# Startup phase reworked: weight and x^T feed batching, PSUM banks for the bias products, and timing of the small constant loads

A Trainium2 kernel in raw Bass for eight cores, reviewed for correctness before it was run.

## The reference

~~~python
import numpy as np
import jax
import jax.numpy as jnp
def _softmax(x, axis=-1):
    return jax.nn.softmax(x, axis=axis)
def _gelu(x):
    return jax.nn.gelu(x, approximate=True)
def _silu(x):
    return jax.nn.silu(x)
def _sigmoid(x):
    return jax.nn.sigmoid(x)
def _layernorm(x, axis=-1, eps=1e-5):
    m = jnp.mean(x, axis=axis, keepdims=True)
    v = jnp.var(x, axis=axis, keepdims=True)
    return (x - m) / jnp.sqrt(v + eps)
def _scatter_add(tgt, idx, src, axis=0):
    return tgt.at[idx].add(src)
def _segment_sum(src, seg, n):
    return jax.ops.segment_sum(src, seg, n)
kernel_name = 'mk_seq_postln_d1_jaxref_1024_c2f0b5'
def setup_inputs(seed: int = 0):
    np.random.seed(seed)
    _w = jnp.asarray
    def _L0_attn_setup():
        import jax, jax.numpy as jnp
        import numpy as np
        import math
        D = 1024
        key = jax.random.key(seed)
        ks = jax.random.split(key, 5)
        B, S = (4, 2048)
        scale = 1.0 / math.sqrt(D)
        x = jax.random.normal(ks[0], (B, S, D), dtype=jnp.float32)
        W_qkv = jax.random.normal(ks[1], (D, 3 * D), dtype=jnp.float32) * scale
        b_qkv = jax.random.normal(ks[2], (3 * D,), dtype=jnp.float32) * 0.01
        W_out = jax.random.normal(ks[3], (D, D), dtype=jnp.float32) * scale
        b_out = jax.random.normal(ks[4], (D,), dtype=jnp.float32) * 0.01
        return {'x': x, 'W_qkv': W_qkv, 'b_qkv': b_qkv, 'W_out': W_out, 'b_out': b_out}
    _L0_attn_in = _L0_attn_setup()
    def _L0_ffn_setup():
        import jax, jax.numpy as jnp
        import numpy as np
        DM, NE, ES, ESZ = (1024, 16, 4, 64)
        BATCH, SEQ = (8, 2048)
        key = jax.random.key(seed)
        k = jax.random.split(key, 5)
        scale = 0.02
        return {'x': jax.random.normal(k[0], (BATCH, SEQ, DM), dtype=jnp.float32), 'controller': jax.random.normal(k[1], (DM, NE, ES), dtype=jnp.float32) * scale, 'f1': jax.random.normal(k[2], (DM, NE, ES, ESZ), dtype=jnp.float32) * scale, 'f2': jax.random.normal(k[3], (NE, ES, ESZ, DM), dtype=jnp.float32) * scale, 'bias': jax.random.normal(k[4], (NE, ES, ESZ), dtype=jnp.float32) * scale}
    _L0_ffn_in = _L0_ffn_setup()
    _d = {
        "L0_attn_x": _L0_attn_in["x"],
        "L0_attn_W_qkv": _L0_attn_in["W_qkv"],
        "L0_attn_b_qkv": _L0_attn_in["b_qkv"],
        "L0_attn_W_out": _L0_attn_in["W_out"],
        "L0_attn_b_out": _L0_attn_in["b_out"],
        "L0_ffn_controller": _L0_ffn_in["controller"],
        "L0_ffn_f1": _L0_ffn_in["f1"],
        "L0_ffn_f2": _L0_ffn_in["f2"],
        "L0_ffn_bias": _L0_ffn_in["bias"],
    }
    _x0 = _d["L0_attn_x"]
    _d["L0_attn_x"] = jax.random.normal(jax.random.fold_in(jax.random.key(seed), 1), (8, 4096, 1024), dtype=_x0.dtype)
    del _x0
    return _d
def reference(L0_attn_x, L0_attn_W_qkv, L0_attn_b_qkv, L0_attn_W_out, L0_attn_b_out, L0_ffn_controller, L0_ffn_f1, L0_ffn_f2, L0_ffn_bias):
    def _L0_attn_ref(x, W_qkv, b_qkv, W_out, b_out):
        import jax, jax.numpy as jnp
        import numpy as np
        import math
        D = 1024
        qkv = x @ W_qkv + b_qkv
        q, k, v = jnp.split(qkv, 3, axis=-1)
        inv_sqrt_d = 1.0 / math.sqrt(D)
        scores = jnp.einsum('bqd,bkd->bqk', q, k) * inv_sqrt_d
        attn = jax.nn.softmax(scores, axis=-1)
        ctx = jnp.einsum('bqk,bkd->bqd', attn, v)
        return ctx @ W_out + b_out
    def _L0_ffn_ref(x, controller, f1, f2, bias):
        import jax, jax.numpy as jnp
        import numpy as np
        DM, NE, ES, ESZ = (1024, 16, 4, 64)
        BATCH, SEQ = (8, 2048)
        ne = controller.shape[1]
        d = x.shape[-1]
        grouped = x.reshape(x.shape[:-2] + (-1, ne, d))
        logits = jnp.einsum('...btd,des->...btes', grouped, controller)
        tie = jnp.linspace(0.0, 1e-06, ne, dtype=logits.dtype).reshape(ne, 1, 1)
        logits = logits + tie
        perm = (logits == jnp.max(logits, axis=-3, keepdims=True)).astype(x.dtype)
        sel = jnp.einsum('...btd,...btes->...besd', grouped, perm)
        inner = jax.nn.relu(jnp.einsum('...besd,desf->...besf', sel, f1) + bias)
        inter = jnp.einsum('...besf,esfd->...besd', inner, f2)
        out = jnp.einsum('...besd,...btes->...btd', inter, perm)
        return out.reshape(x.shape)
    x = L0_attn_x
    x = _layernorm(x + _L0_attn_ref(x, L0_attn_W_qkv, L0_attn_b_qkv, L0_attn_W_out, L0_attn_b_out), axis=-1)
    x = _layernorm(x + _L0_ffn_ref(x, L0_ffn_controller, L0_ffn_f1, L0_ffn_f2, L0_ffn_bias), axis=-1)
    return x
~~~

## The kernel before

This version passed the check below.

Parts that the change does not touch are left out, as marked.

~~~python
import numpy as np
import ml_dtypes
from contextlib import ExitStack
import concourse.bass as bass
import concourse.mybir as mybir
from concourse.bass_utils import run_bass_kernel_spmd
F32 = mybir.dt.float32
BF16 = mybir.dt.bfloat16
AF = mybir.ActivationFunctionType
ALU = mybir.AluOpType
AX = mybir.AxisListType
S = 4096
D = 1024
NC = 8
ES = 64
FW = 64
G = S // 16
NT = S // 128
NH = 2 * NT
SCALE = 1.0 / 32.0
class Line:
    def __init__(self, sem):
        self.sem = sem
        self.n = 0
        self.ops = []
        self.passed = {}
    def wait(self, *tokens):
        for t in tokens:
            if t is not None and t[1] > self.passed.get(t[0], 0):
                self.passed[t[0]] = t[1]
                self.ops.append(("wait", t[0], t[1]))
    def do(self, fn):
        self.ops.append(("do", fn, None))
    def mark(self, fn):
        self.n += 1
        self.ops.append(("mark", fn, self.sem))
        return (self.sem, self.n)
def build_nc():
    nc = bass.Bass("TRN2", target_bir_lowering=False)
    def din(name, shape, dt=F32):
        return nc.dram_tensor(name, shape, dt, kind="ExternalInput").ap()
    x_d = din("x", [S, D])
    xt_d = din("xt", [D, S])
    wqt_d = din("wqt", [D, D])
    wkt_d = din("wkt", [D, D])
    wvt_d = din("wvt", [D, D])
    wo_d = din("wo", [D, D])
    bcol_d = din("bcol", [128, 24])
    bout_d = din("bout_t", [128, D])
    ctrl_d = din("ctrl", [128, NC * 128])
    f1_d = din("f1", [32 * 128, 1024])
    f2_d = din("f2", [ES * FW, D])
    fbias_d = din("fbias_t", [128, 32])
    tie_d = din("tie", [128, 136])
    glmask_d = din("glmask", [128, 8])
    ident_d = din("ident", [128, 128], BF16)
    y_d = nc.dram_tensor("y", [S, D], F32, kind="ExternalOutput").ap()
    hsp_d = nc.dram_tensor("hsp", [S, D], BF16, kind="Internal").ap()
    f1b_d = nc.dram_tensor("f1b", [32 * 128, 1024], BF16, kind="Internal").ap()
    f2b_d = nc.dram_tensor("f2b", [ES * FW, D], BF16, kind="Internal").ap()
    stack = ExitStack()
    def sb(name, shape, dt):
        return stack.enter_context(nc.sbuf_tensor(name, shape, dt))
    A = sb("arenaA", [128, 32768], BF16)
    B = sb("xT", [128, 32768], BF16)
    V = sb("vw", [128, 32768], BF16)
    WC = sb("wcrow", [128, 1024], F32)
    PC = sb("permC", [128, S], BF16)
    CB = sb("ctrlb", [128, NC * 128], BF16)
    IDT = sb("identb", [128, 128], BF16)
    FBT = sb("fbias", [128, 32], F32)
    GLM = sb("glm", [128, 8], F32)
    BC = sb("bcols", [128, 24], F32)
    BCB = sb("bcolsb", [128, 24], BF16)
    UB = sb("ubias", [128, 8], F32)
    SM = sb("small", [128, 64], F32)
    BN = sb("bnbuf", [128, 160], F32)
    PS = stack.enter_context(nc.psum_tensor("ps", [128, 4096], F32))
    def bank(i):
        return PS[:, i * 512:(i + 1) * 512]
    WV, WO, W2, AM = 0, 8192, 16384, 24576
    QP, P, PT, XR, HB, HT, RT = 0, 4096, 6144, 10240, 16384, 18432, 20480
    XRF = A[:, XR:XR + 6144].bitcast(F32)
    LGF = A[:, RT:RT + 544].bitcast(F32)
    LG = LGF[:, 0:128]
    TIE = LGF[:, 128:256]
    PEN = LGF[:, 256:264]
    GMX = LGF[:, 264:272]
    SCR = A[:, RT + 544:RT + 1568]
    PTM = A[:, 22528:24576]
    WQ, WK, STG = 0, 8192, 16384
    STF = V[:, STG:STG + 16384].bitcast(F32)
    CO = PC[:, 0:2048].bitcast(F32)
    BO = PC[:, 2048:4096].bitcast(F32)
    EPS = SM[:, 0:1]
    T, VE, C, GP, SP = Line("sT"), Line("sV"), Line("sC"), Line("sG"), Line("sS")
    chans = {}
    def dma(q, chan, dst, src, **kw):
        chans[chan] = chans.get(chan, 0) + 16
        q.ops.append(("dma", lambda e, d=dst, s=src, k=kw: e.dma_start(d, s, **k), chan))
        return (chan, chans[chan])
    def mm(out, lhsT, rhs, first, last, mark=False, **kw):
        fn = lambda e, o=out, l=lhsT, r=rhs, a=first, z=last, k=kw: e.matmul(o, l, r, start=a, stop=z, **k)
        if mark:
            return T.mark(fn)
        T.do(fn)
    def tpose(out, src, ident):
        return T.mark(lambda e, o=out, s=src, i=ident: e.transpose(o, s, i))
    def act(out, src, func, **kw):
        return C.mark(lambda e, o=out, s=src, f=func, k=kw: e.activation(o, s, f, **k))
    def ve(method, *a, **kw):
        return VE.mark(lambda e, m=method, a=a, k=kw: m(e, *a, **k))
    copy = lambda e, *a, **k: e.tensor_copy(*a, **k)
    tt = lambda e, *a, **k: e.tensor_tensor(*a, **k)
    ts = lambda e, *a, **k: e.tensor_scalar(*a, **k)
    stt = lambda e, *a, **k: e.scalar_tensor_tensor(*a, **k)
    rmax = lambda e, *a, **k: e.reduce_max(*a, **k)
    recip = lambda e, *a, **k: e.reciprocal(*a, **k)
    bns = lambda e, *a, **k: e.bn_stats(*a, **k)
    bna = lambda e, *a, **k: e.bn_aggr(*a, **k)
    mset = lambda e, *a, **k: e.memset(*a, **k)
    d_bc = dma(C, "bc", BC[:], bcol_d)
    t_eps = ve(mset, EPS, 1e-5)
    C.wait(t_eps)
    act(SM[:, 1:2], EPS, AF.Identity)
    VE.wait(d_bc)
    t_bcb = ve(copy, BCB[:], BC[:])
    def rows(src, d, col, width, dst):
        return (src[d * 128:(d + 1) * 128, col:col + width], dst)
    def halves(src, k, half, at, arena):
        return (src[k * 256:(k + 1) * 256, half * 512:half * 512 + 512].rearrange("(t p) c -> p t c", p=128),
                arena[:, at + k * 2048:at + (k + 1) * 2048].rearrange("p (t c) -> p t c", t=2)[:, :, half * 512:half * 512 + 512])
    feeds = []
    for right, left, r_at, l_at, arena in ((wkt_d, wqt_d, WK, WQ, V), (wo_d, wvt_d, WO, WV, A)):
        for k in range(4):
            for d in (2 * k, 2 * k + 1):
                feeds.append(rows(right, d, 0, 1024, arena[:, r_at + d * 1024:r_at + (d + 1) * 1024]))
            feeds.append(halves(left, k, 0, l_at, arena))
        for k in range(4):
            feeds.append(halves(left, k, 1, l_at, arena))
    for b in range(4):
        for c in range(NC):
            feeds.append(rows(xt_d, c, b * 1024, 1024, B[:, c * S + b * 1024:c * S + (b + 1) * 1024]))
    fed = [None] * len(feeds)
    def feed(j):
        src, dst = feeds[j]
        slot = STF[:, (j % 8) * 1024:(j % 8 + 1) * 1024]
        if len(dst.shape) == 3:
            slot = slot.rearrange("p (t c) -> p t c", t=2)
        if j >= 8:
            SP.wait(fed[j - 8])
        landed = dma(SP, "st%d" % (j % 8), slot, src)
        if j % 2 == 0:
            VE.wait(landed)
            fed[j] = ve(copy, dst, slot)
        else:
            C.wait(landed)
            fed[j] = act(dst, slot, AF.Identity)
    bank_free = [None] * 8
    def product(dst, left, right, first_feed, part):
        for d in range(NC):
            T.wait(fed[first_feed + d // 2 * 3 + d % 2], fed[first_feed + (12 + d // 2 if part else d // 2 * 3 + 2)])
            for r in range(4):
                for h in range(2):
                    bk = r * 2 + h
                    if d == 0:
                        T.wait(bank_free[bk])
                    row = part * 4 + r
                    done = mm(bank(bk), left(d)[:, row * 128:(row + 1) * 128],
                              right(d)[:, h * 512:(h + 1) * 512], d == 0, d == NC - 1, mark=True)
                    if d == NC - 1:
                        out = A[:, dst + row * 1024 + h * 512:dst + row * 1024 + (h + 1) * 512]
                        yield bk, done, out
    def evacuate(triples):
        toks = []
        for n, (bk, done, out) in enumerate(triples):
            if n % 2 == 0:
                VE.wait(done)
                bank_free[bk] = ve(copy, out, bank(bk))
            else:
                C.wait(done)
                bank_free[bk] = act(out, bank(bk), AF.Identity)
            toks.append(bank_free[bk])
        return toks
    wk = lambda d: V[:, WK + d * 1024:WK + (d + 1) * 1024]
    wq = lambda d: V[:, WQ + d * 1024:WQ + (d + 1) * 1024]
    wv = lambda d: A[:, WV + d * 1024:WV + (d + 1) * 1024]
    wo = lambda d: A[:, WO + d * 1024:WO + (d + 1) * 1024]
    def feed_to(n):
        while fed_n[0] < n:
            feed(fed_n[0])
            fed_n[0] += 1
    fed_n = [0]
    feed_to(15)
    am_done = evacuate(list(product(AM, wq, wk, 0, 0)))
    feed_to(23)
    am_done += evacuate(list(product(AM, wq, wk, 0, 1)))
    feed_to(27)
    T.wait(t_bcb, bank_free[0], bank_free[1], bank_free[2])
    for m in range(NC):
        for d in range(NC):
            t_u = mm(bank(0)[:, m:m + 1], wk(d)[:, m * 128:(m + 1) * 128], BCB[:, d:d + 1],
                     d == 0, d == NC - 1, mark=(d == NC - 1))
    for h in range(2):
        for d in range(NC):
            t_wc = mm(bank(1 + h), BCB[:, 8 + d:9 + d].broadcast_to([128, 128]),
                      wq(d)[:, h * 512:(h + 1) * 512], d == 0, d == NC - 1, mark=(d == NC - 1))
    VE.wait(t_u)
    t_ub = ve(copy, UB[:], bank(0)[:, 0:8])
    VE.wait(t_wc)
    t_wcs = ve(copy, WC[:], PS[:, 512:3 * 512])
    bank_free[0], bank_free[1], bank_free[2] = t_ub, t_wcs, t_wcs
    feed_to(35)
    GP.wait(fed[30])
    d_bo = dma(GP, "bo", BO, bout_d)
    d_cb = dma(GP, "cb", CB[:], ctrl_d)
    d_id = dma(GP, "id", IDT[:], ident_d)
    d_fb = dma(GP, "fb", FBT[:], fbias_d)
    d_gl = dma(GP, "gl", GLM[:], glmask_d)
    w2_done = evacuate(list(product(W2, wv, wo, 16, 0)))
    feed_to(42)
    w2_done += evacuate(list(product(W2, wv, wo, 16, 1)))
    T.wait(bank_free[0], bank_free[1])
    for h in range(2):
        for d in range(NC):
            t_co = mm(bank(h), BCB[:, 16 + d:17 + d].broadcast_to([128, 128]),
                      wo(d)[:, h * 512:(h + 1) * 512], d == 0, d == NC - 1, mark=(d == NC - 1))
    VE.wait(t_co, d_bo)
    t_co2 = ve(tt, CO, PS[:, 0:1024], BO, ALU.add)
    bank_free[0], bank_free[1] = t_co2, t_co2
    def values(t, bank_of):
        if t % 8 == 0:
            b = t // 8
            T.wait(*[fed[32 + b * 8 + c] for c in range(NC)])
        if t < 12:
            feed_to(min(42 + 2 * (t + 1), 64))
        if t == 16:
            VE.wait(*fed)
        for h in range(2):
            bk = bank_of(h)
            T.wait(bank_free[bk])
            for c in range(NC):
                done = mm(bank(bk), B[:, c * S + t * 128:c * S + (t + 1) * 128],
                          A[:, W2 + c * 1024 + h * 512:W2 + c * 1024 + (h + 1) * 512],
                          c == 0, c == NC - 1, mark=(c == NC - 1))
            VE.wait(done, t_co2)
            bank_free[bk] = ve(tt, V[:, t * 1024 + h * 512:t * 1024 + (h + 1) * 512],
                               bank(bk), CO[:, h * 512:(h + 1) * 512], ALU.add)
        return bank_free[bk], done
    T.wait(*w2_done)
    for t in range(NT - 2):
        values(t, lambda h: (t * 2 + h + 2) % 8)
    cast_tok = [None, None]
    casts = [0]
    def cast_piece(n):
        if n < 32:
            cast_tok[0] = dma(GP, "fc1", f1b_d[n * 128:(n + 1) * 128, :], f1_d[n * 128:(n + 1) * 128, :])
        else:
            m = n - 32
            cast_tok[1] = dma(GP, "fc2", f2b_d[m * 128:(m + 1) * 128, :], f2_d[m * 128:(m + 1) * 128, :])
    XV = lambda i: XRF[:, (i % 3) * 1024:(i % 3 + 1) * 1024]
    HV = lambda i: A[:, HB + (i % 2) * 1024:HB + (i % 2 + 1) * 1024]
    HTV = lambda i: A[:, HT + (i % 2) * 1024:HT + (i % 2 + 1) * 1024]
    def sm(i, k, n=1):
        o = 4 + (i % 2) * 28 + k
        return SM[:, o:o + n]
    x_land = [None] * NT
    xr_free = [None] * NT
    c_tok = [None] * NT
    mx_tok = {}
    nb_tok = {}
    ex_tok = {}
    pt_tok = {}
    ct_tok = {}
    fac_tok = [None] * NT
    w_tok = [None] * NT
    m1_tok = [None] * NT
    m2_tok = [None] * NT
    agg_tok = [None] * NT
    rs_tok = [None] * NT
    h_tok = [None] * NT
    ht_tok = [None] * NT
    hst_tok = [None] * NT
    lgm_tok = [None] * NT
    lg_tok = [None] * NT
    prm_tok = [None] * NT
    ptr_tok = [None] * NT
    ptm_tok = [None] * NT
    d_tie = [None]
    def load_x(i):
        if i < NT:
            SP.wait(xr_free[i - 3] if i >= 3 else t_co)
            x_land[i] = dma(SP, "xr%d" % (i % 3), XV(i), x_d[i * 128:(i + 1) * 128, :])
    q_done = [None]
    def q_block(b):
        for m in range(NC):
            bk = m % 4
            T.wait(bank_free[bk])
            for c in range(NC):
                done = mm(bank(bk), A[:, AM + c * 1024 + m * 128:AM + c * 1024 + (m + 1) * 128],
                          B[:, c * S + b * 512:c * S + (b + 1) * 512], c == 0, c == NC - 1, mark=(c == NC - 1))
            q_done[0] = done
            C.wait(done)
            bank_free[bk] = act(A[:, QP + m * 512:QP + (m + 1) * 512], bank(bk), AF.Identity, bias=UB[:, m:m + 1])
        return bank_free[3]
    def scores(n):
        i, h = n // 2, n % 2
        for kb in range(4):
            T.wait(bank_free[kb])
            for c in range(NC):
                done = mm(bank(kb), A[:, QP + c * 512 + (i % 4) * 128:QP + c * 512 + (i % 4 + 1) * 128],
                          B[:, c * S + h * 2048 + kb * 512:c * S + h * 2048 + (kb + 1) * 512],
                          c == 0, c == NC - 1, mark=(c == NC - 1))
            mx_tok[n, kb] = done
    def maximum(n, kb):
        VE.wait(mx_tok[n, kb])
        mx_tok[n, kb] = ve(rmax, sm(n // 2, kb), bank(kb), AX.X)
    def row_const(i):
        VE.wait(x_land[i], t_wcs, c_tok[i - 1] if i >= 1 else None)
        c_tok[i] = ve(stt, SCR if i else A[:, PT + 2048:PT + 3072], XV(i), 1.0, WC[:], ALU.mult, ALU.mult, accum_out=sm(i, 5))
    def half_bias(n):
        i, h = n // 2, n % 2
        VE.wait(mx_tok[n, 3], ex_tok.get((n - 1, 1)))
        t = ve(rmax, sm(i, 4), sm(i, 0, 4), AX.X)
        VE.wait(t)
        t = ve(tt, sm(i, 6 + h), sm(i, 4), sm(i, 5), ALU.add)
        VE.wait(t)
        nb_tok[n] = ve(ts, sm(i, 8), sm(i, 6 + h), sm(i, 5), -SCALE, ALU.subtract, ALU.mult)
    def exponent(n):
        i, h = n // 2, n % 2
        C.wait(nb_tok[n])
        for p in range(2):
            C.wait(pt_tok.get((n - 1, p)))
            ex_tok[n, p] = act(A[:, P + p * 1024:P + (p + 1) * 1024], PS[:, p * 1024:(p + 1) * 1024], AF.Exp,
                               bias=sm(i, 8), scale=SCALE, accum_out=sm(i, 10 + 2 * h + p))
            bank_free[2 * p] = bank_free[2 * p + 1] = ex_tok[n, p]
    def turn(n):
        for p in range(2):
            SP.wait(ex_tok[n, p], ct_tok.get(n - 2))
            dst = A[:, PT + (n % 2) * 2048 + p * 1024:PT + (n % 2) * 2048 + (p + 1) * 1024].rearrange(
                "p (c r) -> p c r", c=8)
            pt_tok[n, p] = dma(SP, "pt%d" % ((n % 2) * 2 + p), dst, A[:, P + p * 1024:P + (p + 1) * 1024],
                               transpose=True)
    def context(n):
        i, h = n // 2, n % 2
        if n == 0:
            T.wait(t_co_used)
        for kt in range(16):
            if kt % 8 == 0:
                T.wait(pt_tok[n, kt // 8])
            for v in range(2):
                bk = 4 + 2 * h + v
                if kt == 0:
                    T.wait(bank_free[bk])
                done = mm(bank(bk), A[:, PT + (n % 2) * 2048 + kt * 128:PT + (n % 2) * 2048 + (kt + 1) * 128],
                          V[:, (h * 16 + kt) * 1024 + v * 512:(h * 16 + kt) * 1024 + (v + 1) * 512],
                          kt == 0, kt == 15, mark=(kt == 15))
        ct_tok[n] = done
    def weights_of(i):
        VE.wait(nb_tok[2 * i], nb_tok[2 * i + 1])
        t = ve(tt, sm(i, 14), sm(i, 6), sm(i, 7), ALU.max)
        VE.wait(t)
        t = ve(ts, sm(i, 15), sm(i, 14), -SCALE, None, ALU.mult)
        C.wait(t)
        t = act(sm(i, 16, 2), sm(i, 6, 2), AF.Exp, bias=sm(i, 15), scale=SCALE)
        VE.wait(t, ex_tok[2 * i + 1, 1])
        t = ve(tt, sm(i, 18, 2), sm(i, 10, 4).rearrange("p (h t) -> p h t", t=2)[:, :, 0],
               sm(i, 10, 4).rearrange("p (h t) -> p h t", t=2)[:, :, 1], ALU.add)
        VE.wait(t)
        t = ve(tt, sm(i, 18, 2), sm(i, 18, 2), sm(i, 16, 2), ALU.mult)
        VE.wait(t)
        t = ve(tt, sm(i, 20), sm(i, 18), sm(i, 19), ALU.add)
        VE.wait(t)
        t = ve(recip, sm(i, 21), sm(i, 20))
        VE.wait(t)
        w_tok[i] = ve(ts, sm(i, 22, 2), sm(i, 16, 2), sm(i, 21), None, ALU.mult)
    def merge1(i):
        VE.wait(ct_tok[2 * i], w_tok[i], x_land[i])
        m1_tok[i] = ve(stt, XV(i), PS[:, 4 * 512:6 * 512], sm(i, 22), XV(i), ALU.mult, ALU.add)
        bank_free[4] = bank_free[5] = m1_tok[i]
    def merge2(i):
        VE.wait(ct_tok[2 * i + 1], m1_tok[i])
        m2_tok[i] = ve(stt, XV(i), PS[:, 6 * 512:8 * 512], sm(i, 23), XV(i), ALU.mult, ALU.add)
        bank_free[6] = bank_free[7] = m2_tok[i]
    def stats(i):
        VE.wait(m2_tok[i])
        o = (i % 2) * 16
        ve(bns, BN[:, o:o + 6], XV(i)[:, 0:512])
        t = ve(bns, BN[:, o + 6:o + 12], XV(i)[:, 512:1024])
        VE.wait(t)
        agg_tok[i] = ve(bna, BN[:, o + 12:o + 14], BN[:, o:o + 12])
    def rstd(i):
        o = (i % 2) * 16
        C.wait(agg_tok[i], t_eps)
        t = act(BN[:, o + 14:o + 15], BN[:, o + 13:o + 14], AF.Ln, bias=EPS)
        C.wait(t)
        rs_tok[i] = act(BN[:, o + 14:o + 15], BN[:, o + 14:o + 15], AF.Exp, scale=-0.5)
    def normal(i):
        o = (i % 2) * 16
        VE.wait(rs_tok[i], hst_tok[i - 2] if i >= 2 else None, ht_tok[i - 2] if i >= 2 else None)
        h_tok[i] = ve(ts, HV(i), XV(i), BN[:, o + 12:o + 13], BN[:, o + 14:o + 15], ALU.subtract, ALU.mult)
        xr_free[i] = h_tok[i]
    def store_h(i):
        GP.wait(h_tok[i])
        hst_tok[i] = dma(GP, "h%d" % (i % 2), hsp_d[i * 128:(i + 1) * 128, :], HV(i))
        SP.wait(h_tok[i], lgm_tok[i - 2] if i >= 2 else None)
        ht_tok[i] = dma(SP, "ht%d" % (i % 2), HTV(i).rearrange("p (c r) -> p c r", c=8), HV(i), transpose=True)
    def chosen_bank(i):
        return (3, 3) if i == NT - 1 else (6, 4)
    def logits(i):
        bk = chosen_bank(i)[0]
        T.wait(ht_tok[i], bank_free[bk], d_cb)
        for c in range(NC):
            done = mm(bank(bk)[:, 0:128], CB[:, c * 128:(c + 1) * 128], HTV(i)[:, c * 128:(c + 1) * 128],
                      c == 0, c == NC - 1, mark=(c == NC - 1))
        lgm_tok[i] = done
    def choose(i):
        bk = chosen_bank(i)[0]
        VE.wait(lgm_tok[i], d_tie[0])
        t = ve(tt, LG, bank(bk)[:, 0:128], TIE, ALU.add)
        bank_free[bk] = t
        VE.wait(t)
        l3 = LG.rearrange("p (g t) -> p g t", t=16)
        t = ve(rmax, GMX, l3, AX.X)
        VE.wait(t)
        t = ve(tt, GMX, GMX, PEN, ALU.add)
        VE.wait(t, t_co_used)
        prm_tok[i] = ve(tt, PC[:, i * 128:(i + 1) * 128].rearrange("p (g t) -> p g t", t=16), l3,
                        GMX.unsqueeze(2).broadcast_to([128, 8, 16]), ALU.is_equal)
    def turn_perm(i):
        bk = chosen_bank(i)[1]
        T.wait(prm_tok[i], bank_free[bk], d_id)
        ptr_tok[i] = tpose(bank(bk)[:, 0:64].bitcast(BF16), PC[:, i * 128:(i + 1) * 128], IDT[:])
    def keep_perm(i):
        VE.wait(ptr_tok[i])
        bk = chosen_bank(i)[1]
        v = bank(bk)[:, 0:64].bitcast(BF16).rearrange("p (q g e) -> p q e g", q=2, g=2)
        ptm_tok[i] = ve(rmax, PTM[:, i * 64:(i + 1) * 64].rearrange("p (q e) -> p q e", q=2), v, AX.X)
        bank_free[bk] = ptm_tok[i]
    SEL, INN, PB, F1S = 0, 8192, (24576, 16384), 28672
    INP, YS = (0, 16384), 24576
    YF = A[:, YS:YS + 8192].bitcast(F32)
    ST, MV, RS, SH = 32, 128, 144, 152
    hl_tok = {}
    pb_tok = {}
    g_tok = {}
    sel_tok = {}
    f1_ld = [None] * 32
    f1_tok = {}
    f2_ld = []
    in_tok = {}
    s_tok = {}
    inp_tok = {}
# ... lines 454 to 463 left out
    def load_h(k, lo, hi, half):
        SP.wait(mx_tok[NH - 1, 3], pt_tok[NH - 1, 0], pt_tok[NH - 1, 1], *[hst_tok[t] for t in range(lo, hi)])
        cols = slice(half * 512, half * 512 + 512)
        tok = dma(SP, "hl%d" % (k + 10 * half),
                  B[:, lo * 1024:hi * 1024].rearrange("p (t d) -> p t d", d=1024)[:, :, cols],
                  hsp_d[lo * 128:hi * 128, :].rearrange("(t p) d -> p t d", p=128)[:, :, cols])
# ... lines 470 to 472 left out
    def choices(ec, b):
        GP.wait(*[ptm_tok[t] for t in range(b * 8, b * 8 + 8)])
        GP.wait(d_gl, am_free[0])
        if ec == 1:
            GP.wait(hst_tok[NT - 1], hst_tok[NT - 2], ht_tok[NT - 1], ht_tok[NT - 2], lgm_tok[NT - 1])
        if ec >= 2:
            GP.wait(g_tok[(ec - 2) * 8 + 7, 2 * b + 1])
        o = PB[ec % 2] + b * 1024
        dst = A[:, o:o + 1024].rearrange("p (t g e i) -> p t g e i", t=8, g=2, e=16)
        src = PTM[:, b * 512:(b + 1) * 512].rearrange("p (t e) -> p t e", t=8)[:, :, ec * 16:(ec + 1) * 16]
        for g in range(2):
            pb_tok[ec, b] = GP.mark(lambda e, d=dst[:, :, g], s=src, g=g: e.tensor_tensor(
                d, s.unsqueeze(3).broadcast_to([128, 8, 16, 4]),
                GLM[:, g * 4:(g + 1) * 4].unsqueeze(1).unsqueeze(1).broadcast_to([128, 8, 16, 4]), ALU.mult))
    def gather(u, b, q):
        ec, c = u // 8, u % 8
        bk = b % 4 if u >= 3 or b >= 6 else b % 3
        T.wait(bank_free[bk], pb_tok[ec, b // 2])
        for k in range(4):
            t = b * 4 + k
            T.wait(hl_tok[t, c // 4])
            o = PB[ec % 2] + t * 128
            done = mm(bank(bk)[:, k * 128:(k + 1) * 128],
                      B[:, t * 1024 + c * 128:t * 1024 + (c + 1) * 128], A[:, o:o + 128],
                      k == 0, k == 3, mark=(k == 3))
        g_tok[u, b] = done
        src = bank(bk).rearrange("p (t x i) -> p x t i", t=4, i=4)
        o = SEL + (u % 2) * 4096
        dst = A[:, o:o + 4096].rearrange("p (x b t i) -> p x b t i", x=32, b=8, i=4)[:, :, b]
# ... lines 502 to 504 left out
        else:
            tok = ve(copy, dst, src)
        bank_free[bk] = tok
        sel_tok[u, b] = tok
    def load_f1(u):
        SP.wait(am_free[0], cast_tok[0], f1_tok.get((u - 4, True)))
        o = F1S + (u % 4) * 1024
        f1_ld[u] = dma(SP, "f1%d" % (u % 4), A[:, o:o + 1024], f1b_d[u * 128:(u + 1) * 128, :])
    def product1(u, parts=(0, 1)):
        ec, c = u // 8, u % 8
# ... lines 515 to 518 left out
        for pl in range(8):
            if c == 0 and pl % 2 == 0:
                T.wait(bank_free[4 + pl // 2])
            out = PS[:, 2048 + pl * 256:2048 + (pl + 1) * 256].rearrange("p (g n) -> p g n", g=2)
            for r in range(2):
                pos = 4 * (pl // 2) + 2 * r + pl % 2
                done = mm(out[64 * r:64 * r + 64, :, lo:hi], A[:, o + (pl * 2 + r) * 64:o + (pl * 2 + r + 1) * 64],
                          sel[:, :, pos, lo:hi], c == 0 and pl % 2 == 0 and lo == 0, c == 7 and pl % 2 == 1,
                          mark=(pl == 7 and r == 1))
        for k in parts:
            f1_tok[u, k == 1] = done
    def rectify(ec):
        for pl in range(8):
            pr = ec * 8 + pl
            q = C if (pl // 2) % 2 == 0 else VE
            q.wait(f1_tok[ec * 8 + 7, True], d_fb)
            src = PS[:, 2048 + pl * 256:2048 + (pl + 1) * 256].rearrange("p (g b i) -> p g b i", g=2, b=4)
            dst = A[:, INN:INN + 8192].rearrange("p (b r g i) -> p r g b i", b=4, r=32, g=2)[:, pr]
            if q is C:
                tok = act(dst, src, AF.Relu, bias=FBT[:, pr:pr + 1])
            else:
                tok = ve(ts, dst, src, FBT[:, pr:pr + 1], 0.0, ALU.add, ALU.max)
            in_tok[pr] = tok
            bank_free[4 + pl // 2] = tok
    def load_f2(k):
        SP.wait(ct_tok[NH - 1], cast_tok[1])
        f2_ld.append(dma(SP, "f2%d" % k, V[:, k * 4096:(k + 1) * 4096].rearrange("p (r d) -> p r d", d=1024),
                         f2b_d[k * 512:(k + 1) * 512, :].rearrange("(r p) d -> p r d", p=128)))
    def made_in(j, k):
        return (k % (4 if j < 3 else 2)) * 2
    def product2(j, k):
# ... lines 550 to 553 left out
        for m in range(2):
            for h in range(2):
                for r in range(2):
                    pr = h * 16 + 2 * k + m
                    T.wait(f2_ld[pr // 4], in_tok[pr])
                    lo, hi = 64 * r, 64 * r + 64
                    done = mm(PS[64 * h:64 * h + 64, (b0 + r) * 512 + m * 256:(b0 + r) * 512 + (m + 1) * 256],
                              A[lo:hi, INN + b * 2048 + pr * 64:INN + b * 2048 + (pr + 1) * 64],
                              V[lo:hi, pr * 1024 + dq * 256:pr * 1024 + (dq + 1) * 256],
                              m == 0, m == 1, mark=(m == 1 and h == 1 and r == 1))
        s_tok[j, k] = done
    def product2_out(j, k, q):
        b0 = made_in(j, k)
        src = PS[:, b0 * 512:b0 * 512 + 1024].rearrange("p (e d w) -> p d e w", e=4, w=2)
        o = INP[j % 2]
        dst = A[:, o:o + 8192].rearrange("p (d e w) -> p d e w", e=32, w=2)[:, :, 4 * k:4 * k + 4]
# ... lines 570 to 572 left out
        else:
            tok = ve(copy, dst, src)
        bank_free[b0] = bank_free[b0 + 1] = tok
        inp_tok[j, k] = tok
# ... lines 577 to 588 left out
    def hrv(m):
        if m >= 52:
            return A[:, INP[0] + (m - 52) * 512:INP[0] + (m - 51) * 512]
        return WC[:].bitcast(BF16)[:, (m % 4) * 512:(m % 4 + 1) * 512]
    def load_hr(m, q=SP):
        b, i, half, t = place(m)
        q.wait(c_tok[NT - 1], sw_tok[14] if m >= 52 else co_tok[m - 4] if m >= 4 else None)
        hr_ld[m] = dma(q, "hr%d" % (m % 4 if m < 52 else m - 48), hrv(m), hsp_d[t * 128:(t + 1) * 128, half * 512:(half + 1) * 512])
    def combine(m):
        b, i, half, t = place(m)
        bk = summed_in(m)
        T.wait(bank_free[bk], hr_ld[m], sw_tok[m // 8 * 2], sw_tok[m // 8 * 2 + 1])
        mm(bank(bk), IDT[:], hrv(m), True, False)
        vals = B[:, half * 16384:(half + 1) * 16384].rearrange("p (g d k w) -> p g d k w", g=16, k=2, w=2)
        for k in range(4):
            done = mm(bank(bk)[32 * k:32 * k + 32, :], PC[:, t * 128 + k * 32:t * 128 + (k + 1) * 32],
                      vals[:, 2 * i + k // 2, :, k % 2], False, True, mark=(k == 3), tile_position=(0, 32 * k))
        co_tok[m] = done
        if m + 4 < 52:
            load_hr(m + 4)
    def combine_last(m, part):
        b, i, half, t = place(m)
        bk = summed_in(m)
        if part == 0:
            T.wait(bank_free[bk], hr_ld[m], sw_tok[14])
            mm(bank(bk), IDT[:], hrv(m), True, False)
        else:
            T.wait(sw_tok[15])
        vals = B[:, 16384:32768].rearrange("p (g d k w) -> p g d k w", g=16, k=2, w=2)
        for k in range(4):
            done = mm(bank(bk)[32 * k:32 * k + 32, part * 256:(part + 1) * 256],
                      PC[:, t * 128 + k * 32:t * 128 + (k + 1) * 32],
                      vals[:, 2 * i + k // 2, part * 128:(part + 1) * 128, k % 2], False, part == 1,
                      mark=(k == 3), tile_position=(0, 32 * k))
        co_tok[m] = done
    def stats2(m):
# ... lines 625 to 630 left out
        else:
            src = bank(summed_in(m))
        st_tok[m] = ve(bns, BN[:, o:o + 6], src)
        if half:
# ... lines 635 to 658 left out
    def keep_last(m):
        b, i, half, t = place(m)
        C.wait(co_tok[m], y_dma[m - 16])
        po_tok[m] = act(YF[:, i * 512:(i + 1) * 512], bank(summed_in(m)), AF.Identity)
        bank_free[summed_in(m)] = po_tok[m]
    def second_last(m):
# ... lines 665 to 667 left out
        C.wait(sh_last[i // 2 * 2], sw_tok[14] if i < 2 else sw_tok[15])
        po_tok[m] = act(out, bank(summed_in(m)), AF.Identity, scale=BN[:, RS + i:RS + i + 1],
                        bias=BN[:, SH + i:SH + i + 1])
        SP.wait(po_tok[m])
        y_dma[m] = dma(SP, "yb%d" % (m - 54), y_d[t * 128:(t + 1) * 128, 512:1024], out)
    def first_last(m, q):
        b, i, half, t = place(m)
# ... lines 675 to 678 left out
        else:
            VE.wait(rs_last[i // 2 * 2], po_tok[m - 8], st_tok[m - 8])
            tok = ve(ts, first, first, BN[:, MV + i * 2:MV + i * 2 + 1], BN[:, RS + i:RS + i + 1],
                     ALU.subtract, ALU.mult)
        GP.wait(tok)
        y_dma[m - 8] = dma(GP, "ya%d" % i, y_d[t * 128:(t + 1) * 128, 0:512], first)
    def shift2(g):
        b, q = g // 2, g % 2
# ... lines 687 to 691 left out
    def finish2(m):
# ... lines 693 to 695 left out
        if not half:
            C.wait(st_tok[m], y_dma[m - 16] if m >= 16 else f1_tok[31, True])
            po_tok[m] = act(first, bank(bk), AF.Identity)
        else:
            o = MV + i * 2
# ... lines 701 to 707 left out
            C.wait(lgm_tok[NT - 1], s_tok[3, 7], s_tok[7, 7] if b else None)
            po_tok[m] = act(second, bank(bk), AF.Identity, scale=BN[:, RS + i:RS + i + 1], bias=BN[:, SH + i:SH + i + 1])
            SP.wait(po_tok[m])
            y_dma[m] = home_used[place_y] = dma(SP, "yb%d" % (place_y + 20), y_d[t * 128:(t + 1) * 128, 512:1024], second)
            GP.wait(sh_tok[t // 4], po_tok[m - 8])
            first_tok[m] = GP.mark(lambda e, f=first, o=o, i=i: e.tensor_scalar(
                f, f, BN[:, o:o + 1], BN[:, RS + i:RS + i + 1], ALU.subtract, ALU.mult))
            GP.wait(first_tok[m])
            y_dma[m - 8] = dma(GP, "ya%d" % i, y_d[t * 128:(t + 1) * 128, 0:512], first)
        bank_free[bk] = po_tok[m]
    homes = [A[:, INN + k * 1024:INN + (k + 1) * 1024].bitcast(F32) for k in (0, 1)]
    homes += [CB[:].bitcast(F32)]
    homes += [A[:, INN + k * 1024:INN + (k + 1) * 1024].bitcast(F32) for k in (2, 3)]
    home_used = [None] * 5
    homes_taken = [0]
    for i in range(3):
        load_x(i)
    T.wait(t_ub)
    C.wait(t_co, t_ub)
    q_block(0)
    row_const(0)
# ... lines 729 to 737 left out
    SP.wait(v_T)
    d_tie[0] = dma(SP, "tie", LGF[:, 128:264], tie_d)
    for n in range(NH + 2):
        e = n + 1
# ... lines 742 to 777 left out
        if n < NH:
            GP.wait(ct_tok.get(n - 1))
            while casts[0] < min(64, (n + 1) * 64 // 52):
                cast_piece(casts[0])
                casts[0] += 1
# ... lines 783 to 838 left out
    for j in range(16):
# ... lines 840 to 844 left out
        for k in range(8):
# ... lines 846 to 850 left out
            if k == 2 and j > 0:
                swap(j - 1)
                if j == 15:
                    for m in (52, 53, 56, 57):
                        load_hr(m, GP)
            if new and 2 <= k <= 5:
                combine((j - 3) * 4 + k - 2)
# ... lines 858 to 864 left out
    for m in (58, 59, 54, 55, 60, 61, 62, 63):
        load_hr(m, GP)
    for m in range(48, 52):
        finish2(m)
# ... lines 869 to 912 left out
    for c, v in chans.items():
        if c[:2] in ("ya", "yb"):
            (GP if c[1] == "a" else SP).wait((c, v))
    for q in (T, VE, C):
        GP.wait((q.sem, q.n))
    names = [q.sem for q in (T, VE, C, GP, SP)] + list(chans)
    sems = {s: stack.enter_context(nc.semaphore(s)) for s in names}
    def run(q, e):
# ... lines 921 to 930 left out
    with stack:
        block.tensor(lambda e: run(T, e))
        block.vector(lambda e: run(VE, e))
        block.scalar(lambda e: run(C, e))
        block.gpsimd(lambda e: run(GP, e))
        block.sync(lambda e: run(SP, e))
    return nc
def _lay_out(W_qkv, b_qkv, W_out, b_out, controller, f1, f2, fbias):
# ... lines 939 to 946 left out
    tie = np.tile(np.linspace(0.0, 1e-6, 16, dtype=np.float32), (128, 8))
# ... lines 948 to 951 left out
    return {
# ... lines 953 to 955 left out
        "bout_t": cc(np.tile(f32(b_out), (128, 1))),
# ... lines 957 to 979 left out
~~~

## The change

The change retimes the opening of the kernel so that the tensor engine starts and continues with less waiting on staged feeds. Fewer feeds are queued on the copying engines ahead of three of the four weight products, so their PSUM evacuations come earlier in the queues. The `u` and `wc` bias products move to banks 5 to 7, leaving banks 0 to 4 free for the next product as soon as they are evacuated. The constants needed only later (`CB`, `IDT`, `FBT`, `GLM`) are loaded after the x^T feeds, so they do not compete with weight traffic for DMA bandwidth.

~~~diff
--- before.py
+++ after.py
@@ -190,36 +190,32 @@
         while fed_n[0] < n:
             feed(fed_n[0])
             fed_n[0] += 1
     fed_n = [0]
-    feed_to(15)
+    feed_to(13)
     am_done = evacuate(list(product(AM, wq, wk, 0, 0)))
     feed_to(23)
     am_done += evacuate(list(product(AM, wq, wk, 0, 1)))
     feed_to(27)
-    T.wait(t_bcb, bank_free[0], bank_free[1], bank_free[2])
+    T.wait(t_bcb, bank_free[5], bank_free[6], bank_free[7])
     for m in range(NC):
         for d in range(NC):
-            t_u = mm(bank(0)[:, m:m + 1], wk(d)[:, m * 128:(m + 1) * 128], BCB[:, d:d + 1],
+            t_u = mm(bank(5)[:, m:m + 1], wk(d)[:, m * 128:(m + 1) * 128], BCB[:, d:d + 1],
                      d == 0, d == NC - 1, mark=(d == NC - 1))
     for h in range(2):
         for d in range(NC):
-            t_wc = mm(bank(1 + h), BCB[:, 8 + d:9 + d].broadcast_to([128, 128]),
+            t_wc = mm(bank(6 + h), BCB[:, 8 + d:9 + d].broadcast_to([128, 128]),
                       wq(d)[:, h * 512:(h + 1) * 512], d == 0, d == NC - 1, mark=(d == NC - 1))
     VE.wait(t_u)
-    t_ub = ve(copy, UB[:], bank(0)[:, 0:8])
+    t_ub = ve(copy, UB[:], bank(5)[:, 0:8])
     VE.wait(t_wc)
-    t_wcs = ve(copy, WC[:], PS[:, 512:3 * 512])
-    bank_free[0], bank_free[1], bank_free[2] = t_ub, t_wcs, t_wcs
-    feed_to(35)
-    GP.wait(fed[30])
+    t_wcs = ve(copy, WC[:], PS[:, 3072:4096])
+    bank_free[5], bank_free[6], bank_free[7] = t_ub, t_wcs, t_wcs
+    feed_to(34)
+    GP.wait(fed[27])
     d_bo = dma(GP, "bo", BO, bout_d)
-    d_cb = dma(GP, "cb", CB[:], ctrl_d)
-    d_id = dma(GP, "id", IDT[:], ident_d)
-    d_fb = dma(GP, "fb", FBT[:], fbias_d)
-    d_gl = dma(GP, "gl", GLM[:], glmask_d)
     w2_done = evacuate(list(product(W2, wv, wo, 16, 0)))
-    feed_to(42)
+    feed_to(39)
     w2_done += evacuate(list(product(W2, wv, wo, 16, 1)))
     T.wait(bank_free[0], bank_free[1])
     for h in range(2):
         for d in range(NC):
@@ -231,10 +227,10 @@
     def values(t, bank_of):
         if t % 8 == 0:
             b = t // 8
             T.wait(*[fed[32 + b * 8 + c] for c in range(NC)])
-        if t < 12:
-            feed_to(min(42 + 2 * (t + 1), 64))
+        if t < 13:
+            feed_to(min(39 + 2 * (t + 1), 64))
         if t == 16:
             VE.wait(*fed)
         for h in range(2):
             bk = bank_of(h)
@@ -249,8 +245,13 @@
         return bank_free[bk], done
     T.wait(*w2_done)
     for t in range(NT - 2):
         values(t, lambda h: (t * 2 + h + 2) % 8)
+    GP.wait(fed[61])
+    d_cb = dma(GP, "cb", CB[:], ctrl_d)
+    d_id = dma(GP, "id", IDT[:], ident_d)
+    d_fb = dma(GP, "fb", FBT[:], fbias_d)
+    d_gl = dma(GP, "gl", GLM[:], glmask_d)
     cast_tok = [None, None]
     casts = [0]
     def cast_piece(n):
         if n < 32:
~~~

## The check

The check is the build for the chip, then a run in the instruction-level simulator with its race detector on. The run must end, and the outputs must be finite and agree with the reference within bounds. The ways it can end:

A. it passes
B. a data race: two accesses to the same memory (SBUF, PSUM or DRAM) that nothing orders, a PSUM bank conflict among them
C. a semaphore race: a wait that different increments can meet, or an increment or clear that is not ordered with a wait and can change what the wait sees
D. deadlock or hang: instructions wait on each other for ever, whether the build finds the cycle, the simulator stops, or the run times out
E. NaN or inf turns up in an output or on the way
F. wrong values: finite, but they differ from the reference by more than the check allows
G. a read of memory that was never written or still holds another tile's data, or an access out of bounds
H. the build refuses the kernel: no space, an operand or instruction that the hardware rules do not allow, or a check of the builder such as low-precision accumulation
I. the chip stops the program with an error

## The review, before the run

The central hazard is the way tokens are made. `Line.wait` skips a `None` token, and `fed[j]` stays `None` until `feed(j)` has been called in Python. Every lowered `feed_to` bound must therefore still cover every index named by a wait that is built before the next `feed_to` call. `feed_to(n)` creates feeds 0 to n-1.

**Feed bounds against waits**
- AM part 0 waits on `fed[0..11]`; `feed_to(13)` gives 0..12. Safe.
- AM part 1 adds `fed[12..15]`; `feed_to(23)` precedes it. Safe.
- W2 part 0 waits on `fed[16..27]`; `feed_to(34)` gives 0..33. Safe.
- W2 part 1 waits on `fed[28..31]`. Safe.
- `GP.wait(fed[27])` and `GP.wait(fed[61])` name existing tokens. The values loop reaches 63 at t=11 and 64 at t=12.
- `values(0)` runs `T.wait(*[fed[32 + b * 8 + c] for c in range(NC)])`, which names `fed[32..39]`. The last call before it is `feed_to(39)`, so only 0..38 exist. `feed_to(41)` comes after the wait, inside the same call. `fed[39]` is `None` and its wait is dropped. The old bound of 42 covered it.
- t=8 needs 40..47 and the loop has reached 55 by then. t=16 and t=24 are covered as well.

**Does anything else order feed 39?** Its destination is `B[:, 7*S : 7*S+1024]`, written by ScalarE because 39 is odd. The t=0 matmul with c=7 reads `B[:, 7*S : 7*S+128]`.
- The largest ScalarE count that T has waited for is from the W2 part 1 evacuation, through `w2_done`. Those marks precede feed 39 in ScalarE's list, so they do not cover it.
- `bank_free[2]` and `bank_free[3]` at t=0 are also W2 evacuation tokens.
- `fed[38]` is a VectorE token and implies nothing about ScalarE's feed 39.
- Feed 39 waits only for its DMA, which waits for `fed[31]`, so the write is not ordered after the read either.

The c=7 matmuls of the first row tiles therefore read SBUF that ScalarE writes with no semaphore between them. In time the copy may well finish first: 16 `t_co` matmuls and seven matmuls of the tile stand between the last W2 product and the read. Then the values would come out right, but the detector should still report the missing order. If the copy were late, the read would meet unwritten memory.

**Banks 5 to 7**
- T waits for `bank_free[5..7]` from AM part 1 before it writes them.
- `PS[:, 3072:4096]` is exactly banks 6 and 7.
- `t_ub` and `t_wcs` replace the free tokens before W2 reuses the banks. Safe.
- `t_co` still waits for banks 0 and 1.

**Constants**
- `BO` lies in `PC` and has no earlier user.
- `CB`, `IDT`, `FBT` and `GLM` have no earlier visible reader. `logits`, `turn_perm`, `rectify` and `choices` wait for `d_cb`, `d_id`, `d_fb` and `d_gl`. Safe.

**Staging and V reuse**
- Each slot is rewritten only after `SP.wait(fed[j - 8])`.
- `values` reaches the staging half of `V` at t=16, after `VE.wait(*fed)`, when all 64 tokens exist. Safe.

**Deadlock**
- Each product waits for feed copies and for earlier `bank_free` tokens, all queued ahead of its evacuations on VectorE and ScalarE. No cycle found.

**Numerics and build**
- Shapes, dtypes and arithmetic are unchanged.

Least trust: `feed_to(39)` against the t=0 wait in `values`.

Chances: A 5%, B 83%, C 1%, D 2%, E 4%, F 1%, G 3%, H 1%, I 0%.

Forecast: B

## The result

The version failed with a data race.

~~~text
RaceCondition: Single-core race (core 0)
READ(xT) without proper synchronization with prior op WRITE(xT) which is Activation instruction #38, but this READ is only synchronized with Activation instructions through #37.
Prior Instruction I-13000 : ACT Activation out=[dt.bfloat16@xT_set+28672:[[32768, 128], [1, 1024]]] in=[dt.float32@vw_set+15360:[[16384, 128], [1, 1024]], 0, 1, 0] func=ActivationFunctionType.Identity  update:S[sC]++1
Current Instruction I-454 :  PE Matmult out=[dt.float32@ps_set+1024:[[4096, 128], [1, 512]]] in=[dt.bfloat16@arenaA_set+23552:[[32768, 128], [1, 512]], dt.bfloat16@xT_set+28672:[[32768, 128], [1, 128]]] start_tensor_calc=False stop_tensor_calc=True tile_size=(128, 128) tile_position=(0, 0)  update:S[sT]++1
~~~

## The repair

A later version passed the same check. Against the failing version:

~~~diff
--- before.py
+++ after.py
@@ -210,32 +210,33 @@
     VE.wait(t_wc)
     t_wcs = ve(copy, WC[:], PS[:, 3072:4096])
     bank_free[5], bank_free[6], bank_free[7] = t_ub, t_wcs, t_wcs
     feed_to(34)
     GP.wait(fed[27])
     d_bo = dma(GP, "bo", BO, bout_d)
     w2_done = evacuate(list(product(W2, wv, wo, 16, 0)))
     feed_to(39)
     w2_done += evacuate(list(product(W2, wv, wo, 16, 1)))
+    feed_to(41)
     T.wait(bank_free[0], bank_free[1])
     for h in range(2):
         for d in range(NC):
             t_co = mm(bank(h), BCB[:, 16 + d:17 + d].broadcast_to([128, 128]),
                       wo(d)[:, h * 512:(h + 1) * 512], d == 0, d == NC - 1, mark=(d == NC - 1))
     VE.wait(t_co, d_bo)
     t_co2 = ve(tt, CO, PS[:, 0:1024], BO, ALU.add)
     bank_free[0], bank_free[1] = t_co2, t_co2
     def values(t, bank_of):
         if t % 8 == 0:
             b = t // 8
             T.wait(*[fed[32 + b * 8 + c] for c in range(NC)])
-        if t < 13:
-            feed_to(min(39 + 2 * (t + 1), 64))
+        if t < 12:
+            feed_to(min(41 + 2 * (t + 1), 64))
         if t == 16:
             VE.wait(*fed)
         for h in range(2):
             bk = bank_of(h)
             T.wait(bank_free[bk])
             for c in range(NC):
                 done = mm(bank(bk), B[:, c * S + t * 128:c * S + (t + 1) * 128],
                           A[:, W2 + c * 1024 + h * 512:W2 + c * 1024 + (h + 1) * 512],
                           c == 0, c == NC - 1, mark=(c == NC - 1))
~~~

## Which parts matter

Each of these was run through the same check:

- only the part of the repair at lines 219 to 219 (from `T.wait(bank_free[0], bank_free[1])`) of the failing version: passed the check
- only the part of the repair at lines 231 to 232 (from `if t < 13:`) of the failing version: failed with a data race, as before

## Why

The fault is a `feed_to` bound lowered below an index that a later wait names. `feed_to(39)` now precedes W2 part 1, where the passing version had `feed_to(42)`. After it, only feeds 0 to 38 exist.

`values(0)` begins with `T.wait(*[fed[32 + b * 8 + c] for c in range(NC)])`, which with `b = 0` names `fed[32]` to `fed[39]`. At that moment in the Python trace `fed[39]` is still `None`. `Line.wait` tests `if t is not None`, so it drops the wait silently. Two statements later `feed_to(min(39 + 2 * (t + 1), 64))` becomes `feed_to(41)` and creates feeds 39 and 40, too late for the wait already recorded.

The tool's operands identify both sides.
- **The write.** Its output is `xT_set+28672`, which is 7 * 4096, so c = 7 and b = 0: feed 32 + 7 = 39. Its input is `vw_set+15360`, which is 8192 + 7 * 1024 in fp32 elements: staging slot 7, and 39 % 8 is 7. Odd feeds go to ScalarE, as the message says.
- **The read.** The matmul writes `ps_set+1024`, bank 2, which is t = 0, h = 0. Its moving operand `arenaA_set+23552` is W2 + 7 * 1024, so c = 7. Its stationary operand is the first 128 columns of the block that feed 39 writes.

The tensor engine's newest ScalarE token is the last W2 part 1 evacuation, reached through `T.wait(*w2_done)`. Feed 39 is the next ScalarE mark after it. That is the gap of one between #37 and #38. Counting marks in the printed code gives 36 and 37, one less on each side. What accounts for the offset is not shown, and the identification does not depend on it.

The line that repairs this is `feed_to(41)`, added after W2 part 1 and before the `t_co` matmuls. Feeds 39 and 40 then exist when `values(0)` builds its wait, so T receives a real ScalarE token for feed 39. This is a true ordering, so it cures the race rather than hiding it. That line alone passed the check.

The edit to `if t < 13:` and its `feed_to` does not remove the race. Run alone it failed with a data race, as before. It still creates feed 39 after the wait, only with a larger bound of 43. With `feed_to(41)` in place it merely raises each trip's bound by two feeds, up to the cap of 64. Without the edit, the call at t = 0 does nothing and the bound of 64 is still reached at t = 12.

By the code, `feed_to(40)` at the same place would also supply the missing token, since only `fed[39]` was missing. Moving the feed call ahead of the wait inside `values` would also supply the token. Both are not run.

The bank change to 5, 6 and 7, `feed_to(13)`, `feed_to(34)`, and the later loads of `CB`, `IDT`, `FBT` and `GLM` play no part. The repaired version keeps them all and passes.

The evidence does not show whether the read would come before or after the copy in time on a chip. By the code, the h = 1, c = 7 matmul of t = 0 lacks the same wait; the tool reported only the first read.

## On a chip

It could do harm: the Trainium skill, in "Trainium Architecture — The Big Picture", says that engines run in parallel, synchronise only through semaphores, and that unsynchronised access to the same memory is a real hazard. If ScalarE's copy came late, the c = 7 matmuls of the first row tile would multiply old SBUF contents and the first value rows would be wrong, with no wait to stop them. How often that timing would occur is shown nowhere.

## The review in hindsight

The forecast was right in letter and cause. The deciding step was to list, for each lowered `feed_to` bound, the highest `fed` index that a later wait names. Against `feed_to(39)` stood `fed[32..39]`, and `Line.wait` drops `None`.

The second step closed the escape routes. The review asked what ScalarE count T already held and found the W2 part 1 evacuations, marked just before feed 39. The tool's #37 against #38 shows that same gap. It also checked the opposite order, read before write, and found nothing there either.

The review named the c = 7 matmul at t = 0 and the region starting at `7*S`, which are the operands in the message. Its remark that the copy "may well finish first" was correctly kept apart from the verdict: the detector objects to the missing order, and no run shows the timing on a chip.

## What to carry to other kernels

When tokens are filled in as the program is traced and a wait skips `None`, moving a producer later can delete a wait without any error. After changing a batching bound, list every index each later wait names and check that each was created before that wait is built, not merely in the same function. Then check whether some other token the waiter already holds covers the missing one. Raising the bound after the wait does not help, as the partial repair showed.
